# A change to a kernel

A Trainium2 kernel in raw Bass. Each change is traced through the code before it is run; then its result is given, and at the end why.

## The inputs

From the reference program:

~~~python
kernel_name = 'mk_seq_preln_d2_jaxref_r8_cf7c97'
~~~

The reference program's inputs, by name, type and shape:

~~~text
L0_attn_hidden_states: float32 [1, 1024, 512]
L0_attn_in_proj_w: float32 [10304, 512]
L0_attn_conv_weight: float32 [6144, 4]
L0_attn_conv_bias: float32 [6144]
L0_attn_dt_bias: float32 [64]
L0_attn_A_log: float32 [64]
L0_attn_D: float32 [64]
L0_attn_norm_weight: float32 [4096]
L0_attn_out_proj_w: float32 [512, 4096]
L0_ffn_gate_qweight: int32 [64, 1376]
L0_ffn_gate_scales: float32 [4, 1376]
L0_ffn_gate_qzeros: int32 [4, 172]
L0_ffn_gate_g_idx: int32 [512]
L0_ffn_up_qweight: int32 [64, 1376]
L0_ffn_up_scales: float32 [4, 1376]
L0_ffn_up_qzeros: int32 [4, 172]
L0_ffn_up_g_idx: int32 [512]
L0_ffn_down_qweight: int32 [172, 512]
L0_ffn_down_scales: float32 [10, 512]
L0_ffn_down_qzeros: int32 [10, 64]
L0_ffn_down_g_idx: int32 [1376]
L1_attn_Wq: float32 [512, 16, 32]
L1_attn_bq: float32 [16, 32]
L1_attn_Wk: float32 [512, 16, 8]
L1_attn_bk: float32 [16, 8]
L1_attn_Wv: float32 [512, 16, 8]
L1_attn_bv: float32 [16, 8]
L1_ffn_W_base: float32 [512, 512]
L1_ffn_b_base: float32 [512]
L1_ffn_W_router: float32 [8, 512]
L1_ffn_A: float32 [8, 16, 512]
L1_ffn_B: float32 [8, 512, 16]
~~~

## The kernel

This version passes the check below. Parts that the changes do not touch are left out, as marked.

~~~python
from contextlib import ExitStack
import numpy as np
import concourse.bass as bass
from concourse import mybir
F32 = mybir.dt.float32
F32R = mybir.dt.float32r
BF16 = mybir.dt.bfloat16
I32 = mybir.dt.int32
U32 = mybir.dt.uint32
ALU = mybir.AluOpType
ACT = mybir.ActivationFunctionType
AX = mybir.AxisListType
P = 128
L = 1024
D = 512
KT = D // P
HALF = L // 2
NC = L // P
CH = NC // 2
H = 64
# ... lines 21 to 23 left out
GW = HG * HD
NS = 128
TAPS = 4
TILES = GW // P + 2
TB, TC = TILES - 2, TILES - 1
WT = TILES + KT + GW // P
RAW = 4
EPS = 1e-5
LOG_FLOOR = -87.0
# ... lines 33 to 46 left out
def wait(eng, sem, count):
    if isinstance(count, int) and count <= 0:
        return
    eng.wait_ge(sem, count)
# ... lines 51 to 59 left out
def mixer(nc, io, ctx, x_res, ident, mean_var2, rstd2, q_prep):
# ... lines 61 to 64 left out
    def sem(name):
        return ctx.enter_context(nc.semaphore(name))
# ... lines 67 to 71 left out
    conv_w = sb("conv_taps", [P, G, TILES, TAPS + 1])
    norm_w = sb("norm_scale", [P, G, GW // P])
    pre = sb("pre", [P, 2, HALF + TAPS - 1])
    halo = sb("halo", [P, TILES, TAPS - 1])
# ... lines 76 to 96 left out
    dt_t = sb("dt_t", [P, NC, H])
    dtw_t = sb("dtw_t", [P, NC, H])
# ... lines 99 to 102 left out
    tri = sb("tri_mask", [P, P])
    d_b = sb("d_b", [P, H])
    head_c = sb("head_consts", [P, 4])
    stats = sb("stats", [P, NC, 6])
    mean_var = sb("mean_var", [P, NC, 2])
    rstd = sb("rstd", [P, NC])
    m_half = sb("m_half", [P, 1])
    ss = sb("ss", [P, 2])
    ssv = sb("ssv", [P, 2])
    g_rstd = sb("g_rstd", [P, 2])
    xnt = xs
    p_tile, p_gate, p_d0, p_d1 = pb("p_tile"), pb("p_gate"), pb("p_d0"), pb("p_d1")
    p_x, p_in, p_y, p_gb = pb("p_x"), pb("p_in"), pb("p_y"), pb("p_gb")
    parts = nc.dram_tensor("cum_parts", [G, PART, HG, L], BF16, kind="Internal").ap()
    w_rows = io["w"].rearrange("n p c -> (n p) c")
    s_x = [sem(f"s_x{i}") for i in range(NC)]
    s_ident, s_const = sem("s_ident"), sem("s_const")
    s_halved = sem("s_halved")
    s_raw = [sem(f"s_raw{i}") for i in range(RAW)]
    s_dl = [sem("s_dl0"), sem("s_dl1")]
    s_parts = sem("s_parts")
# ... lines 124 to 130 stand in the diff
        sem(f"pe_{k}") for k in ("xt", "gb", "d", "prj", "gate", "zt", "out", "inter", "intra", "stn"))
    s_xs, s_e, s_cin, s_th, s_tg, s_zhi, s_ss, s_whi = (
        sem(f"act_{k}") for k in ("xs", "e", "cin", "th", "tg", "zhi", "ss", "whi"))
    s_head = sem("ve_head")
    s_gm, s_m, s_halo, s_tap, s_xc, s_sg, s_zlo, s_res, s_t, s_y, s_z, s_stu, s_v, s_wloo = (
        sem(f"ve_{k}") for k in ("gm", "m", "halo", "tap", "xc", "sg", "zlo", "res", "t", "y", "z",
                                 "stu", "v", "wloo"))
    s_xdt, s_xw, s_xd, s_std, s_txd, s_rs, s_wlo = (
        sem(f"pool_{k}") for k in ("xdt", "xw", "xd", "std", "txd", "rs", "wlo"))
    MADE_IN = [(0, 1), (2, 3), (4,), (5,)]
    SPLIT_IN = {1: (0, 1), 2: (2, 3), 3: (4,), 4: (5,), 7: (6, 7, 8, 9)}
    LAST = NC * G - 1
    VE_LO = [TILES, TILES + 1] + list(range(TILES + KT, WT))
    POOL_LO = [w for w in range(WT) if w not in VE_LO]
    def lo_count(g, w):
        if w < 0:
            g, w = g - 1, w + WT
        tiles, s = (VE_LO, s_wloo) if w in VE_LO else (POOL_LO, s_wlo)
        return s, g * len(tiles) + tiles.index(w) + 1
    def half_cols(hf):
        return slice(hf * HALF, (hf + 1) * HALF)
    def conv_tiles(g, last, c):
        def made(c):
            if last and c >= CH:
                return []
            half = 2 * g + c // CH + 1
            return [(half * TILES + j, g + c // CH, j, 1 - c // CH) for j in MADE_IN[c % CH]]
        return (made(c - 1)[1:] if c % CH else []), made(c)
# ... lines 159 to 163 left out
    t_v, t_a, t_dt, t_r, t_rem = (xbc[:, j, HALF:L] for j in range(5))
    def by_half(a):
        return a[:].rearrange("p (a c) h -> p a c h", a=2)
    def transposed(p):
        return p[:].rearrange("p (c a h) -> p a c h", c=CH, a=2)
    t_e, t_cum = em[:, 0, 0:HALF], em[:, 1, 0:HALF]
    t_w = y[:, 0, :]
    t_parts = [x[:, 0:GW // 2].bitcast(BF16) for x in (x_dt, x_w, x_d)]
# ... lines 172 to 174 left out
    q_zero = pre[:, 0, 0:NSC + NSD].bitcast(I32)
    q_zero4 = pre[:, 0, GRP:GRP + NSC + NSD].bitcast(I32)
    q_zero1 = pre[:, 0, 2 * GRP:2 * GRP + (NSC + NSD) // 2].bitcast(BF16)
    q_index = pre[:, 1, 0:NGI + NGD].bitcast(I32)
    q_index_f = pre[:, 1, GRP:GRP + NGI + NGD]
    q_shift = pre[:, 1, 2 * GRP:2 * GRP + 1].bitcast(I32)
    block = ctx.enter_context(nc.Block())
    @block.sync
    def _(sp):
        for c in range(NC):
# ... lines 185 to 187 left out
            if c == 3:
                sp.dma_start(head_c[:, 0:2], io["head_c"]).then_inc(s_const, 16)
# ... lines 190 to 194 left out
        for i in range(2):
            sp.dma_start(d_lhs[:, i, :], io["d_lhs"]).then_inc(s_dconst, 16)
            sp.dma_start(d_rhs[:, i, :], io["d_rhs"]).then_inc(s_dconst, 16)
        def load_w(g, w):
            row = at(sp, (g * WT + w) * P)
            before = w - RAW if w >= RAW else w + (WT - 1 - w) // RAW * RAW - WT
            split, count = lo_count(g, before)
            wait(sp, split, at(sp, count))
            sp.dma_start(w_raw[:, w % RAW, :], w_rows[bass.ds(row, P), :]).then_inc(s_raw[w % RAW], 16)
        def load_d(g, c):
            n = g * NC + c
            lhs_row, rhs_row = at(sp, g * PART * HG), at(sp, g * PART)
            wait(sp, s_d, n - 1)
            cs = slice(c * P, (c + 1) * P)
            sp.dma_start(d_lhs[PART:PART + PART * HG, c % 2, :],
                         parts.rearrange("g k h t -> (g k h) t")[bass.ds(lhs_row, PART * HG), cs])\
                .then_inc(s_dl[c % 2], 16)
            sp.dma_start(d_rhs[0:PART, c % 2, :].rearrange("k (h t) -> k h t", h=HG),
                         parts.rearrange("g k h t -> (g k) h t")[bass.ds(rhs_row, PART), :, cs])\
                .then_inc(s_dl[c % 2], 16)
# ... lines 215 to 221 stand in the diff
        sp.wait_ge(s_parts, 16 * PART * 2)
        sp.wait_ge(s_dconst, 64)
        load_d(0, 0)
        load_d(0, 1)
        def group(g, last):
            for c in range(NC):
                if c + 2 < NC:
                    load_d(g, c + 2)
                elif not last:
                    load_d(g + 1, c + 2 - NC)
                if not last:
                    for w in {0: (0, 1, 2, 3), 1: (4, 5), 2: (6, 7), 4: (8, 9)}.get(c, ()):
                        load_w(g + 1, w)
                if last and c == CH:
                    sp.wait_ge(s_xc, 2 * G * TILES)
                    sp.wait_ge(s_tap, 2 * G * TILES * TAPS)
                    for dst, k in ((q_raw, "q_scales"), (q_zero, "q_zeros"), (q_index, "q_index"), (q_shift, "z_shift")):
                        sp.dma_start(dst, io[k]).then_inc(s_q_in, 16)
        def out_weights(g):
            for w in range(TILES + KT, WT):
# ... lines 242 to 259 left out
    def _(pool):
        def group(g, last):
            for c in range(NC):
                n = g * NC + c
                st = g * (NC - 1) + c
                if c > 0:
                    pool.wait_ge(s_stu, n)
                    pool.tensor_tensor(by_head(state_dec[:]), by_head(state[:]), heads(ETOT, c), ALU.mult)\
# ... lines 268 to 272 left out
                pool.tensor_tensor(by_head(x_w[:]), by_head(xs[:, c % 2, :]), heads(DTW, c), ALU.mult)\
                    .then_inc(s_xw, 1)
                wait(pool, s_intra, n)
                pool.tensor_tensor(by_head(x_dt[:]), by_head(xs[:, c % 2, :]), heads(DT, c), ALU.mult)\
# ... lines 277 to 280 left out
                pool.tensor_tensor(by_head(x_d[:]), by_head(xs[:, c % 2, :]),
                                   d_g[:].unsqueeze(2).broadcast_to([P, HG, HD]), ALU.mult)\
                    .then_inc(s_xd, 1)
                splits = () if last else SPLIT_IN.get(c, ())
                for w in splits:
                    if w in POOL_LO:
                        w_rest(g + 1, w)
                if c > 0:
                    pool.wait_ge(s_t, st)
                    pool.wait_ge(s_xd, n + 1)
                    pool.tensor_tensor(y[:, c % 2, :], y[:, c % 2, :], x_d[:], ALU.add).then_inc(s_txd, 1)
        def rstd_of(chunks, count):
            n = chunks.stop - chunks.start
            pool.wait_ge(l2_var, count)
            pool.tensor_tensor(rstd2[:, chunks], rstd2[:, chunks], m_half[:].broadcast_to([P, n]), ALU.pow)\
                .then_inc(l2_rs, 1)
        def norm(m, slot):
            pool.wait_ge(s_v, m + 1)
            pool.tensor_tensor(g_rstd[:, slot:slot + 1], ssv[:, slot:slot + 1], m_half[:], ALU.pow).then_inc(s_rs, 1)
        def w_rest(g, w):
            n = g * WT + w
            pool.wait_ge(s_whi, n + 1)
            pool.tensor_tensor(w_lo[:, w, :], w_raw[:, w % RAW, :], w_hi[:, w, :].bitcast(F32), ALU.subtract)\
                .then_inc(s_wlo, 1)
        pool.memset(m_half[:], -0.5).then_inc(ln_rs, 1)
        pool.wait_ge(ln_rs, 1)
# ... lines 307 to 313 stand in the diff
        with pool.Fori(1, G - 1) as g:
            group(g, False)
        group(G - 1, True)
        norm(LAST, (NC - 1) % 2)
        rstd_of(slice(0, NC - 1), NC)
        rstd_of(slice(NC - 1, NC), NC + 2)
    @block.scalar
    def _(act):
        def w_round(g, w):
            n = g * WT + w
            act.wait_ge(s_raw[w % RAW], 16 * (g * len(range(w % RAW, WT, RAW)) + w // RAW + 1))
            if w < TILES + KT:
                act.activation(w_hi[:, w, :], w_raw[:, w % RAW, :], ACT.Copy).then_inc(s_whi, 1)
            else:
                k = w - TILES - KT
                act.activation(w_hi[:, w, :], w_raw[:, w % RAW, :], ACT.Copy, scale=norm_w[:, bass.ds(g, 1), k])\
                    .then_inc(s_whi, 1)
        def tile_in(T, g, j, bank=0):
# ... lines 332 to 339 stand in the diff
            act.wait_ge(s_tap, TAPS * (T + 1))
            act.activation(conv_th[:, j % 2, :], conv[:, j % 2, :], ACT.Tanh).then_inc(s_th, 1)
        def z_round(m):
            act.wait_ge(s_zt, m + 1)
            act.activation(zt_hi[:].rearrange("p k t -> p (k t)"), p_in[:], ACT.Copy).then_inc(s_zhi, 1)
        def gate_tanh(m):
            act.wait_ge(s_gate, m + 1)
            wait(act, s_sg, m)
            act.activation(gate_th[:], p_gate[:], ACT.Tanh, scale=0.5).then_inc(s_tg, 1)
        def group(g, last):
            for c in range(NC):
                n = g * NC + c
                first = isinstance(g, int) and n == 0
                left, made = conv_tiles(g, last, c)
                splits = () if last else SPLIT_IN.get(c, ())
                for T, tg, j, _ in left:
                    tile_in(T, tg, j)
                act.wait_ge(s_xt, n + 1)
                wait(act, s_xd, n - 1)
                act.activation(xs[:, c % 2, :], p_x[:], ACT.Copy).then_inc(s_xs, 1)
# ... lines 360 to 363 left out
                for k, p in enumerate((p_d0, p_d1)):
                    act.activation(em[:, c % 2, k * 512:(k + 1) * 512], p[:], ACT.Exp).then_inc(s_e, 1)
                for T, tg, j, _ in left:
                    tile_tanh(T, j)
# ... lines 368 to 371 left out
                for T, tg, j, _ in made[:1]:
                    tile_in(T, tg, j)
                    if not left:
                        tile_tanh(T, j)
# ... lines 376 to 383 left out
                    .then_inc(s_ss, 1)
                if left:
                    for T, tg, j, _ in made[:1]:
                        tile_tanh(T, j)
                if not (last and c == NC - 1):
                    gate_tanh(n + 1)
                if c == 0:
                    w_round(g, TILES + KT + 2)
                    w_round(g, TILES + KT + 3)
        for c in range(NC):
            act.wait_ge(ln_tr, c + 1)
            act.activation(xn_hi[:, :, c * P:(c + 1) * P], (p_x, p_in)[c % 2][:].rearrange("p (k t) -> p k t", k=KT),
                           ACT.Copy).then_inc(ln_hi, 1)
            if c >= CH:
                w_round(0, c - CH)
        act.wait_ge(s_halved, 2)
        act.wait_ge(dt_ve, 4)
        act.activation(t_e, t_v, ACT.Abs).then_inc(dt_ac, 1)
        act.wait_ge(dt_ac, 1)
        act.activation(t_e, t_e, ACT.Exp, scale=-1.0).then_inc(dt_ac, 1)
        act.activation(head_c[:, 3:4], head_c[:, 1:2], ACT.Exp).then_inc(dt_ac, 1)
        act.wait_ge(dt_ve, 5)
        act.activation(t_r, t_w, ACT.Ln).then_inc(dt_ac, 1)
        w_round(0, 4)
        w_round(0, 5)
        tile_in(0, 0, 0, 0)
        tile_in(1, 0, 1, 1)
        for w in range(TILES, TILES + KT):
            w_round(0, w)
        act.wait_ge(dt_tp, 4)
        act.activation(by_half(ecum_t), transposed(p_y), ACT.Exp).then_inc(dt_ac, 1)
        act.activation(by_half(dtw_t), transposed(p_gb), ACT.Exp).then_inc(dt_ac, 1)
        act.activation(by_half(etot_t), transposed(p_d0), ACT.Exp).then_inc(dt_ac, 1)
        for j in range(TILES):
            tile_tanh(j, j)
            if j + 2 < TILES:
                tile_in(j + 2, 0, j + 2, j % 2)
        gate_tanh(0)
        group(0, False)
        with act.Fori(1, G - 1) as g:
            group(g, False)
        group(G - 1, True)
        z_round(LAST)
    @block.vector
    def _(ve):
        def first_tap(T, g, j, hf):
            s = j % 2
            wait(ve, s_tap, TAPS * (T - 1))
            if hf == 0:
                ve.memset(pre[:, s, 0:TAPS - 1], 0.0).then_inc(s_halo, 1)
            else:
                ve.tensor_copy(pre[:, s, 0:TAPS - 1], halo[:, j, :]).then_inc(s_halo, 1)
            ve.wait_ge(s_cin, 2 * (T + 1))
            ve.wait_ge(s_halo, T + 1)
            tap(T, g, j, 0)
        def tap(T, g, j, k):
            s = j % 2
            wait(ve, s_tap, TAPS * T + k)
            ve.scalar_tensor_tensor(out=conv[:, s, :], in0=pre[:, s, k:k + HALF],
                                    scalar=conv_w[:, bass.ds(g, 1), j, k],
                                    in1=conv[:, s, :], op0=ALU.mult, op1=ALU.add).then_inc(s_tap, 1)
        def second_tap(T, g, j, hf):
            tap(T, g, j, 1)
        def last_tap(T, g, j, hf):
            tap(T, g, j, 2)
            ve.tensor_copy(halo[:, j, :], pre[:, j % 2, HALF:HALF + TAPS - 1]).then_inc(s_tap, 1)
        def silu(T, g, j, hf):
            ve.wait_ge(s_th, T + 1)
            ve.scalar_tensor_tensor(out=xbc[:, j, half_cols(hf)], in0=conv_th[:, j % 2, :], scalar=1.0,
                                    in1=conv[:, j % 2, :], op0=ALU.add, op1=ALU.mult).then_inc(s_xc, 1)
        def variance(m, slot):
            ve.wait_ge(s_ss, m + 1)
            wait(ve, s_rs, m - 1)
            ve.tensor_scalar(ssv[:, slot:slot + 1], ss[:, slot:slot + 1], 1.0 / GW, EPS, ALU.mult, ALU.add)\
                .then_inc(s_v, 1)
        def z_rest(m):
            ve.wait_ge(s_zhi, m + 1)
            ve.tensor_tensor(zt_lo[:].rearrange("p k t -> p (k t)"), p_in[:],
                             zt_hi[:].rearrange("p k t -> p (k t)").bitcast(F32), ALU.subtract).then_inc(s_zlo, 1)
        def residual(m, c):
# ... lines 464 to 466 left out
            ve.scalar_tensor_tensor(out=x_res[:, c, :], in0=p_y[:], scalar=g_rstd[:, c % 2:c % 2 + 1],
                                    in1=x_res[:, c, :], op0=ALU.mult, op1=ALU.add).then_inc(s_res, 1)
        def gate_silu(m):
            ve.wait_ge(s_tg, m + 1)
            wait(ve, s_z, m)
            ve.scalar_tensor_tensor(out=gate[:], in0=gate_th[:], scalar=1.0, in1=p_gate[:],
                                    op0=ALU.add, op1=ALU.mult).then_inc(s_sg, 1)
        def w_rest(g, w):
            ve.wait_ge(s_whi, g * WT + w + 1)
            raw, hi, lo = w_raw[:, w % RAW, :], w_hi[:, w, :].bitcast(F32), w_lo[:, w, :]
            if w < TILES + KT:
                ve.tensor_tensor(lo, raw, hi, ALU.subtract).then_inc(s_wloo, 1)
            else:
                ve.scalar_tensor_tensor(out=lo, in0=raw, scalar=norm_w[:, bass.ds(g, 1), w - TILES - KT],
                                        in1=hi, op0=ALU.mult, op1=ALU.subtract).then_inc(s_wloo, 1)
# ... lines 482 to 489 left out
        def small_operands():
# ... lines 491 to 495 left out
            for cols, groups in index:
                ve.tensor_scalar(q_index_f[:, cols], q_index[:, cols], 0.0, float(groups), ALU.is_lt, ALU.mult)\
                    .then_inc(s_q_ve, 1)
            ve.wait_ge(s_q_ve, 4)
            ve.tensor_tensor(q_rest, q_raw, q_parts[0], ALU.subtract).then_inc(s_q_ve, 1)
# ... lines 501 to 508 left out
            ve.tensor_tensor(q_rest, q_rest, q_parts[1], ALU.subtract).then_inc(s_q_ve, 1)
            ve.wait_ge(s_q_ve, 11)
            ve.tensor_copy(q_parts[2], q_rest).then_inc(s_q_ve, 1)
        def group(g, last):
            wait(ve, s_xd, g * NC)
            wait(ve, s_t, g * (NC - 1))
            for k, a in enumerate((dt_t, dtw_t, ecum_t, etot_t)):
                ve.tensor_scalar(head_g[:, k, :, :], a[:, :, bass.ds(g * HG, HG)], 1.0, None, ALU.mult)\
                    .then_inc(s_head, 1)
            ve.tensor_scalar(d_g[:], d_b[:, bass.ds(g * HG, HG)], 1.0, None, ALU.mult).then_inc(s_head, 1)
            for c in range(NC):
# ... lines 520 to 529 left out
                ve.tensor_tensor(gm[:], p_gb[:, 0:P], tri[:], ALU.mult).then_inc(s_gm, 1)
# ... lines 531 to 534 left out
                for k in range(2):
                    ve.wait_ge(s_e, 2 * n + k + 1)
                    m = em[:, c % 2, k * 512:(k + 1) * 512].rearrange("p (h t) -> p h t", h=HG // 2)
                    ve.tensor_tensor(m, m, gm[:].unsqueeze(1).broadcast_to([P, HG // 2, P]), ALU.mult)\
# ... lines 539 to 544 left out
                else:
                    for w in SPLIT_IN.get(c, ()):
                        if w in VE_LO:
                            w_rest(g + 1, w)
# ... lines 549 to 563 left out
                if c > 0:
# ... lines 565 to 568 left out
                    ve.tensor_tensor(by_head(y[:, c % 2, :]), by_head(p_in[:]), heads(ECUM, c), ALU.mult)\
# ... lines 570 to 583 left out
                if c == 0:
                    w_rest(g, TILES + KT)
                    w_rest(g, TILES + KT + 1)
# ... lines 587 to 598 left out
                ve.tensor_tensor(z[:], y[:, c % 2, :], gate[:], ALU.mult).then_inc(s_z, 1)
# ... lines 600 to 605 left out
                if c == 0:
                    w_rest(g, TILES + KT + 2)
                    w_rest(g, TILES + KT + 3)
        def ln_rest(c):
            ve.wait_ge(ln_hi, c + 1)
            ve.tensor_tensor(xn_lo[:, :, c * P:(c + 1) * P], (p_x, p_in)[c % 2][:].rearrange("p (k t) -> p k t", k=KT),
                             xn_hi[:, :, c * P:(c + 1) * P].bitcast(F32), ALU.subtract).then_inc(ln_lo, 1)
        for c in range(NC + 3):
            if c < NC:
                ve.wait_ge(s_x[c], 16)
                ve.bn_stats(stats[:, c, :], x_res[:, c, :]).then_inc(ln_st, 1)
            if 2 <= c < NC + 2:
                ve.wait_ge(ln_rs, c)
                wait(ve, ln_tr, c - 3)
                ve.tensor_scalar(xnt[:, c % 2, :], x_res[:, c - 2, :], mean_var[:, c - 2, 0:1],
                                 rstd[:, c - 2:c - 1], ALU.subtract, ALU.mult).then_inc(ln_xn, 1)
            if c < NC:
                ve.wait_ge(ln_st, c + 1)
                ve.bn_aggr(mean_var[:, c, :], stats[:, c, :]).then_inc(ln_var, 1)
            if 3 <= c:
                ln_rest(c - 3)
            if c < NC:
                ve.wait_ge(ln_var, 2 * c + 1)
                ve.tensor_scalar(rstd[:, c:c + 1], mean_var[:, c, 1:2], EPS, None, ALU.add).then_inc(ln_var, 1)
            if c == CH:
                ve.wait_ge(s_const, 16 * 6)
                ve.tensor_scalar(conv_w[:], conv_w[:], 0.5, None, ALU.mult).then_inc(s_halved, 1)
                ve.tensor_scalar(norm_w[:], norm_w[:], 0.5, None, ALU.mult).then_inc(s_halved, 1)
            if c == CH + 1:
                ve.tensor_copy(w_hi[:, WT - 1, :], z[:]).then_inc(dt_ve, 1)
                ve.memset(t_mask, 1.0).then_inc(dt_ve, 1)
                ve.wait_ge(dt_ve, 2)
                ve.tensor_tensor(w_lo[:, WT - 1, :], z[:], w_hi[:, WT - 1, :].bitcast(F32), ALU.subtract)\
                    .then_inc(s_split_dt, 1)
                ve.memset(t_mask[:, 0:HALF:P], 0.0).then_inc(s_split_dt, 1)
        for a in range(2):
            rows = slice(a * H, (a + 1) * H)
            ve.wait_ge(dt_mm, a + 1)
            ve.tensor_scalar(t_v[rows], (p_d0, p_d1)[a][rows, :], head_c[rows, 0:1], None, ALU.add)\
                .then_inc(dt_ve, 1)
        ve.wait_ge(dt_ac, 2)
# ... lines 647 to 679 stand in the diff
        last_tap(0, 0, 0, 0)
        ve.wait_ge(dt_tp, 4)
        ve.tensor_copy(by_half(dt_t), transposed(p_gate)).then_inc(dt_ve, 1)
        w_rest(0, TILES)
        w_rest(0, TILES + 1)
        for j in range(TILES):
            if j + 1 < TILES:
                first_tap(j + 1, 0, j + 1, 0)
                second_tap(j + 1, 0, j + 1, 0)
            silu(j, 0, j, 0)
# ... lines 690 to 698 stand in the diff
            group(g, False)
        group(G - 1, True)
        variance(LAST, (NC - 1) % 2)
        z_rest(LAST)
        row_stats(G - 1, NC - 2)
        variance_of(slice(0, NC - 1))
        residual(LAST, NC - 1)
        row_stats(G - 1, NC - 1)
        variance_of(slice(NC - 1, NC))
    @block.tensor
    def _(pe):
        def conv_tile(T, g, j, hf, bank=None):
            wait(pe, s_cin, 2 * T if bank is None else 2 * (T - 1))
            if hf == 0:
                pe.wait_ge(s_whi, g * WT + j + 1)
                pe.wait_ge(*lo_count(g, j))
            three_pass(pe, (p_d1 if bank else p_tile)[:],
                       lambda k: (w_hi[:, j, k * P:(k + 1) * P], w_lo[:, j, k * P:(k + 1) * P]),
                       lambda k: (xn_hi[:, k, half_cols(hf)], xn_lo[:, k, half_cols(hf)]), KT).then_inc(s_prj, 1)
        def z_transpose(m):
            pe.wait_ge(s_z, m + 1)
# ... lines 720 to 723 left out
            wait(pe, s_sg, m)
            cs = slice(c * P, (c + 1) * P)
            three_pass(pe, p_gate[:], lambda k: (xn_hi[:, k, cs], xn_lo[:, k, cs]),
                       lambda k: (w_hi[:, TILES + k, :], w_lo[:, TILES + k, :]), KT).then_inc(s_gate, 1)
        def next_gate(g, last, n, c):
            if c + 1 < NC:
                gate_product(n + 1, c + 1)
            elif not last:
                pe.wait_ge(s_whi, (g + 1) * WT + TILES + KT)
                pe.wait_ge(*lo_count(g + 1, TILES + 1))
                pe.wait_ge(*lo_count(g + 1, TILES + KT - 1))
                gate_product(n + 1, 0)
        def out_product(m):
            pe.wait_ge(s_zlo, m + 1)
            three_pass(pe, p_y[:], lambda k: (zt_hi[:, k, :], zt_lo[:, k, :]),
                       lambda k: (w_hi[:, TILES + KT + k, :], w_lo[:, TILES + KT + k, :]), GW // P).then_inc(s_out, 1)
        def group(g, last):
            for c in range(NC):
                n = g * NC + c
                first = isinstance(g, int) and n == 0
# ... lines 744 to 750 stand in the diff
                mm.then_inc(s_xt, 1)
# ... lines 752 to 757 stand in the diff
                wait(pe, s_e, 2 * n)
                for k, p in enumerate((p_d0, p_d1)):
                    mm = pe.matmul(p[:], d_lhs[:, c % 2, :], d_rhs[:, c % 2, k * 512:(k + 1) * 512],
                                   start=True, stop=True)
                mm.then_inc(s_d, 1)
                for tile in made[:1]:
                    conv_tile(*tile)
                if not made:
                    next_gate(g, last, n, c)
                if c == 1:
                    pe.wait_ge(s_whi, (g + 1) * WT)
                    pe.wait_ge(*lo_count(g, WT - 1))
                if not first:
                    out_product(n - 1)
                if c > 0:
                    pe.wait_ge(s_stu, n)
                    pe.wait_ge(s_zlo, n)
                    pe.matmul(p_in[:], xbc[:, TC, cs], state[:], start=True, stop=True).then_inc(s_inter, 1)
                pe.wait_ge(s_gm, 2 * (n + 1))
                pe.wait_ge(s_xw, n + 1)
# ... lines 778 to 783 left out
                    mm = pe.matmul(p_y[:, h * HD:(h + 1) * HD], em[:, c % 2, h * P:(h + 1) * P],
                                   x_dt[:, h * HD:(h + 1) * HD], start=True, stop=True)
                mm.then_inc(s_intra, 1)
                if made:
                    next_gate(g, last, n, c)
                for tile in made[1:]:
                    conv_tile(*tile)
        pe.wait_ge(s_ident, 16)
        for c in range(NC):
            pe.wait_ge(ln_xn, c + 1)
            wait(pe, ln_lo, c - 1)
            for k in range(KT):
                mm = pe.transpose((p_x, p_in)[c % 2][:, k * P:(k + 1) * P], xnt[:, c % 2, k * P:(k + 1) * P], ident[:])
            mm.then_inc(ln_tr, 1)
        pe.wait_ge(s_split_dt, 1)
        for a in range(2):
            pe.wait_ge(ln_lo, CH * (a + 1))
            three_pass(pe, (p_d0, p_d1)[a][:],
                       lambda k: (w_hi[:, WT - 1, k * P:(k + 1) * P], w_lo[:, WT - 1, k * P:(k + 1) * P]),
                       lambda k: (xn_hi[:, k, half_cols(a)], xn_lo[:, k, half_cols(a)]), KT).then_inc(dt_mm, 1)
# ... lines 804 to 810 stand in the diff
                    else t_cum[:, (b + 1) * P - 1:(b + 1) * P].broadcast_to([P, P])
                mm = pe.transpose(dst[:, b * P:(b + 1) * P], rows_c, ident[:])
# ... lines 813 to 819 stand in the diff
        gate_product(0, 0)
        group(0, False)
        with pe.Fori(1, G - 1) as g:
            group(g, False)
        group(G - 1, True)
        z_transpose(LAST)
        out_product(LAST)
def swiglu_up(nc, io, ctx, x_res, h, wd_hi, wd_lo, ident, mean_var, rstd, q_prep):
    def sb(name, shape, dt=F32):
        return ctx.enter_context(nc.sbuf_tensor(name, shape, dt))
    def pb(name):
        return ctx.enter_context(nc.psum_tensor(name, [P, 512], F32))
    def sem(name):
        return ctx.enter_context(nc.semaphore(name))
    xn_hi = sb("f_xn_hi", [P, KT, L], F32R)
    xn_lo = sb("f_xn_lo", [P, KT, L], F32R)
    q = sb("q_words", [P, 3, 512], I32)
    q4 = sb("q4", [P, 2, 512], I32)
    wz = sb("wz", [P, 2, 512])
    wf = sb("wf", [P, 2, 512])
# ... lines 840 to 857 left out
    f_zero = sem("f_zero")
    f_gu, f_d, f_shift, f_scales, f_scales_d, f_hot = (
        sem(f"f_{k}") for k in ("gu", "d", "shift", "scales", "scales_d", "hot"))
    ln_xn, ln_tr, ln_hi, ln_lo = (sem(f"fln_{k}") for k in "abcd")
    s_q = [sem(f"f_q{m}") for m in range(3)]
    s_dq, s_g, s_u = (sem(f"f_pe_{k}") for k in ("dq", "g", "u"))
    s_unp, s_wz, s_wf, s_ga, s_h = (sem(f"f_ve_{k}") for k in ("unp", "wz", "wf", "ga", "h"))
    s_hi, s_th, s_lo, s_lod = sem("f_act_hi"), sem("f_act_th"), sem("f_pool_lo"), sem("f_ve_lod")
# ... lines 866 to 911 left out
    def _(pool):
        def rest(t, m, slot):
            pool.wait_ge(s_hi, 3 * t + m + 1)
            pool.tensor_tensor(w_lo[:, m, :], wf[:, slot, :], w_hi[:, m, :].bitcast(F32), ALU.subtract)\
# ... lines 916 to 918 left out
        rest(0, 0, 0)
        rest(0, 1, 1)
        def tile(t, odd):
            if not is_last(t):
                rest(t + 1, 0, 1 - odd)
                rest(t + 1, 1, odd)
        both_tiles(pool, tile)
    @block.scalar
    def _(act):
        def round_w(t, m, slot):
            u = 3 * t + m
            act.wait_ge(s_wf, u + 1)
            if m < 2:
                wait(act, (s_g, s_u)[m], 2 * t)
            act.activation(dest(wd_hi, w_hi, t, m), wf[:, slot, :], ACT.Copy).then_inc(s_hi, 1)
        def tanh(t, hf):
            act.wait_ge(s_g, 2 * t + hf + 1)
            wait(act, s_ga, 2 * t + hf - 1)
            act.activation(g_th[:, hf, :], p_g[hf][:], ACT.Tanh, scale=0.5).then_inc(s_th, 1)
        for c in range(NC):
# ... lines 939 to 945 stand in the diff
            round_w(t, 2, odd)
            tanh(t, 0)
            tanh(t, 1)
            if not is_last(t):
                round_w(t + 1, 0, 1 - odd)
                round_w(t + 1, 1, odd)
        both_tiles(act, tile)
    @block.vector
    def _(ve):
        def dequant(t, m, slot):
            u = 3 * t + m
            ve.wait_ge(s_q[m], 16 * (t + 1))
            wait(ve, s_wz, u - 1)
            ve.tensor_scalar(q4[:, slot, :], q[:, m, :], shift[:, 0:1], 15, ALU.logical_shift_right,
                             ALU.bitwise_and).then_inc(s_unp, 1)
            ve.wait_ge(s_dq, u + 1)
            ve.wait_ge(s_unp, u + 1)
            wait(ve, s_wf, u - 1)
            ve.tensor_tensor(wz[:, slot, :], q4[:, slot, :], p_z[slot][:], ALU.subtract).then_inc(s_wz, 1)
            ve.wait_ge(s_wz, u + 1)
            if m == 1:
                wait(ve, s_lod, t)
            else:
                wait(ve, s_lo, 2 * t + m // 2)
            ve.tensor_tensor(wf[:, slot, :], wz[:, slot, :], p_s[slot][:], ALU.mult).then_inc(s_wf, 1)
        def norm_rows(c):
            wait(ve, ln_tr, c - 1)
            ve.tensor_scalar(rows[:, c % 2, :], x_res[:, c, :], mean_var[:, c, 0:1], rstd[:, c:c + 1],
                             ALU.subtract, ALU.mult).then_inc(ln_xn, 1)
        def norm_rest(c):
            ve.wait_ge(ln_hi, c + 1)
            ve.tensor_tensor(xn_lo[:, :, c * P:(c + 1) * P], p_n[c][:].rearrange("p (k t) -> p k t", k=KT),
# ... lines 978 to 997 stand in the diff
        one_hot(gi_d0, hot_d[0:PART * GD, 0:L], 1)
        one_hot(gi_d1, hot_d[0:PART * GD, L:NI], 1)
        def gate(t, hf):
            ve.wait_ge(s_th, 2 * t + hf + 1)
            wait(ve, s_h, 2 * t + hf - 1)
            ve.scalar_tensor_tensor(out=g_act[:, hf, :], in0=g_th[:, hf, :], scalar=1.0, in1=p_g[hf][:],
                                    op0=ALU.add, op1=ALU.mult).then_inc(s_ga, 1)
        def down_rest(t, slot):
            ve.wait_ge(s_hi, 3 * t + 3)
            ve.tensor_tensor(wd_lo[:, bass.ds(t, 1), :].rearrange("p a n -> p (a n)"), wf[:, slot, :],
                             dest(wd_hi, w_hi, t, 2).bitcast(F32), ALU.subtract).then_inc(s_lod, 1)
        def inner(t, hf):
            ve.wait_ge(s_u, 2 * t + hf + 1)
            ve.wait_ge(s_ga, 2 * t + hf + 1)
            ve.scalar_tensor_tensor(out=h[:, bass.ds(t, 1), half_of(hf)].rearrange("p a t -> p (a t)"),
                                    in0=g_act[:, hf, :], scalar=0.5, in1=p_u[hf][:],
                                    op0=ALU.mult, op1=ALU.mult).then_inc(s_h, 1)
        def tile(t, odd):
            dequant(t, 2, odd)
            gate(t, 0)
# ... lines 1018 to 1027 left out
    def _(pe):
# ... lines 1029 to 1053 left out
        def transpose_rows(c):
            pe.wait_ge(ln_xn, c + 1)
            if c >= CH:
# ... lines 1057 to 1060 left out
        for c in range(CH):
            transpose_rows(c)
        pe.wait_ge(f_hot, 1)
# ... lines 1064 to 1066 left out
        for c in range(CH, NC):
# ... lines 1068 to 1071 left out
        pe.wait_ge(f_hot, 3)
# ... lines 1073 to 1099 left out
def token_tiles(nc, io, ctx, x_res, h, wd_hi, wd_lo, ident):
# ... lines 1101 to 1104 left out
    def sem(name):
        return ctx.enter_context(nc.semaphore(name))
# ... lines 1107 to 1140 left out
    w_in = [sem(f"t_in{k}") for k in range(4)]
    w_wb, w_sum, w_hi_s, w_lo_s, w_lo_b, c_pool = (
        sem(f"t_{k}") for k in ("wb", "sum", "whi", "wlo", "wlob", "cpool"))
    s_a, s_t2, s_t3, s_t4, s_b, s_r, s_c, s_dl = (
        sem(f"t_pe_{k}") for k in ("a", "t2", "t3", "t4", "b", "r", "c", "dl"))
    a_h, a_n2, a_n3, a_hw, a_exp, a_rt = (sem(f"t_act_{k}") for k in ("h", "n2", "n3", "hw", "exp", "rt"))
    g_h, g_lo2, g_m1, g_m2, g_rs2, g_rs3, g_xb = (
        sem(f"t_pool_{k}") for k in ("h", "lo2", "m1", "m2", "rs2", "rs3", "xb"))
    v_add, v_ln2, v_n2, v_qkv, v_m1, v_s, v_den, v_att, v_x3, v_ln3, v_n3, v_lo3, v_rt, v_hw, v_lo4, v_fin = (
        sem(f"t_ve_{k}") for k in ("add", "ln2", "n2", "qkv", "m1", "s", "den", "att", "x3", "ln3",
                                   "n3", "lo3", "rt", "hw", "lo4", "fin"))
    s_store = sem("t_store")
# ... lines 1153 to 1156 left out
    def score_product(eng, d0, d1):
# ... lines 1158 to 1161 left out
        return eng.tensor_tensor(o4, q, k, ALU.mult)
    def value_product(eng, d0, d1):
# ... lines 1164 to 1167 left out
        return eng.tensor_tensor(o4, a, v, ALU.mult)
# ... lines 1169 to 1199 left out
    def _(pool):
        pool.memset(m_half[:], -0.5).then_inc(c_pool, 1)
        def h_rest(c):
            pool.wait_ge(a_h, c + 1)
            pool.tensor_tensor(h_lo[:, c % 2, :, :], h[:, :, c * P:(c + 1) * P], h_hi[:, c % 2, :, :].bitcast(F32), ALU.subtract)\
# ... lines 1205 to 1207 left out
        for n, (hi, lo, raw) in enumerate(weights()[:-1]):
            pool.wait_ge(w_hi_s, n + 1)
            pool.tensor_tensor(lo, raw, hi.bitcast(F32), ALU.subtract).then_inc(w_lo_s, 1)
        def step(i):
# ... lines 1212 to 1216 left out
            if live(b):
                pool.wait_ge(a_n2, 2 * (b + 1))
                pool.tensor_tensor(flat(n2_lo[:]), flat(n2_raw[:]), flat(n2_hi[:]).bitcast(F32), ALU.subtract)\
# ... lines 1220 to 1238 left out
    def _(act):
        def h_round(c):
            wait(act, s_a, c - 1)
            act.activation(h_hi[:, c % 2, :, :], h[:, :, c * P:(c + 1) * P], ACT.Copy).then_inc(a_h, 1)
        h_round(0)
        h_round(1)
        for n, (hi, lo, raw) in enumerate(weights()):
# ... lines 1246 to 1253 left out
            act.activation(hi, raw, ACT.Copy).then_inc(w_hi_s, 1)
        def step(i):
# ... lines 1256 to 1258 left out
            if live(b):
# ... lines 1260 to 1264 left out
                act.activation(flat(n2_raw[:]), p_t2[:], ACT.Copy).then_inc(a_n2, 1)
                act.activation(flat(n2_hi[:]), p_t2[:], ACT.Copy).then_inc(a_n2, 1)
            if live(d):
                act.wait_ge(s_t4, d + 1)
                wait(act, s_dl, d)
                act.activation(hw_hi[:], p_t4[:, 0:P], ACT.Copy).then_inc(a_hw, 1)
            if live(c):
                act.wait_ge(s_t3, c + 1)
                wait(act, s_c, c)
                act.activation(flat(n3_hi[:]), p_t3[:], ACT.Copy).then_inc(a_n3, 1)
            if live(c):
                act.wait_ge(v_rt, 8 * c + 2)
                act.activation(rt[:, 0:1], m8[:, 0:1], ACT.Exp, scale=-1.0, bias=m8[:, 1:2]).then_inc(a_rt, 1)
            if live(b):
                act.wait_ge(v_den, 4 * b + 3)
                act.activation(flat(s[:]), flat(s[:]), ACT.Exp, scale=1.0 / float(np.sqrt(DH))).then_inc(a_exp, 1)
        pipeline(step)
    @block.vector
    def _(ve):
# ... lines 1284 to 1294 left out
        def step(i):
            b, c, d = i - 1, i - 2, i - 3
            k = 8 * c
            if live(c):
# ... lines 1299 to 1302 left out
                ve.reciprocal(den[:], den[:]).then_inc(v_att, 1)
# ... lines 1304 to 1307 left out
            if live(d):
                ve.wait_ge(a_hw, d + 1)
                ve.tensor_tensor(hw_lo[:], p_t4[:, 0:P], hw_hi[:].bitcast(F32), ALU.subtract).then_inc(v_lo4, 1)
            if live(c):
                ve.wait_ge(v_att, 3 * (c + 1))
                ve.tensor_tensor(o[:], o[:], den[:].unsqueeze(2).broadcast_to([P, DH, HK]), ALU.mult).then_inc(v_x3, 1)
# ... lines 1314 to 1320 left out
                ve.tensor_scalar(rows3[:], x_tile(c), mv3[:, 0:1], rs3[:, 1:2], ALU.subtract, ALU.mult).then_inc(v_n3, 1)
# ... lines 1322 to 1327 left out
            if live(c):
                ve.wait_ge(a_n3, c + 1)
                ve.tensor_tensor(flat(n3_lo[:]), p_t3[:], flat(n3_hi[:]).bitcast(F32), ALU.subtract).then_inc(v_lo3, 1)
# ... lines 1331 to 1335 left out
            if live(i):
                ve.wait_ge(g_rs2, i + 1)
                wait(ve, s_t2, i)
                ve.tensor_scalar(rows2[:], x_tile(i), mv2[:, 0:1], rs2[:, 1:2], ALU.subtract, ALU.mult).then_inc(v_n2, 1)
# ... lines 1340 to 1354 left out
            if live(b):
# ... lines 1356 to 1361 left out
                ve.tensor_tensor(s[:], s[:], mx[:].unsqueeze(2).broadcast_to([P, DH, DH]), ALU.subtract)\
                    .then_inc(v_den, 1)
            if live(c):
# ... lines 1365 to 1367 left out
                ve.reciprocal(rt[:, 2:3], rt[:, 1:2]).then_inc(v_rt, 1)
                ve.tensor_scalar(w8b[:], expert[:], sel[:, 1:2], rt[:, 0:1], ALU.is_equal, ALU.mult).then_inc(v_rt, 1)
# ... lines 1370 to 1373 left out
                ve.tensor_scalar(w8b[:], w8[:], rt[:, 2:3], LORA_SCALE, ALU.mult, ALU.mult).then_inc(v_hw, 1)
                ve.wait_ge(v_hw, 2 * c + 1)
                ve.tensor_tensor(hw[:].rearrange("p (e r) -> p e r", e=E), p_r[:, 0:ER].rearrange("p (e r) -> p e r", e=E),
                                 w8b[:].unsqueeze(2).broadcast_to([P, E, RANK]), ALU.mult).then_inc(v_hw, 1)
# ... lines 1378 to 1380 left out
        ve.tensor_tensor(lo, raw, hi.bitcast(F32), ALU.subtract).then_inc(w_lo_b, 1)
# ... lines 1382 to 1469 left out
def layouts(v):
# ... lines 1471 to 1489 left out
    io["head_c"] = np.concatenate([hc, hc], axis=0)
# ... lines 1491 to 1531 left out
    io["wb"] = by_row(f["L1_ffn_W_base"].T)
    io["b_base"] = f["L1_ffn_b_base"].reshape(1, -1)
    io["wa"] = by_row(np.concatenate([f["L1_ffn_A"].reshape(ER, D), f["L1_ffn_W_router"]], axis=0).T)
# ... lines 1535 to 1548 left out
~~~

## The check

Each version is built for the chip and then run in the instruction-level simulator with its race detector on. The run must end, and the outputs must be finite and agree with the reference within bounds. A version can fail by a data race, a semaphore race, a deadlock, NaN or inf, wrong values, a read of memory that it has not written, or a refusal by the build. The simulator fills memory that was never written with NaN and refuses most reads of bytes that still belong to an earlier tile.

## Change 1, to the kernel above

~~~diff
--- before.py
+++ after.py
@@ -124,7 +124,7 @@
     s_dconst = sem("s_dconst")
     ln_st, ln_var, ln_rs, ln_xn, ln_tr, ln_hi, ln_lo = (sem(f"ln_{k}") for k in "abcdefg")
     dt_mm, dt_ve, dt_ac, dt_tp = (sem(f"dt_{k}") for k in ("mm", "ve", "ac", "tp"))
-    s_split_dt = sem("s_split_dt")
+    s_split_dt, dt_pool = sem("s_split_dt"), sem("dt_pool")
     s_q_in, s_q_ve, s_q_out = sem("s_q_in"), sem("s_q_ve"), sem("s_q_out")
     l2_st, l2_var, l2_rs = (sem(f"l2_{k}") for k in ("st", "var", "rs"))
     s_xt, s_gb, s_d, s_prj, s_gate, s_zt, s_out, s_inter, s_intra, s_stn = (
@@ -215,7 +215,7 @@
         for w in range(TILES + KT):
             load_w(0, w)
         for k in range(PART):
-            wait(sp, dt_ve, 13 + k)
+            wait(sp, dt_ve, 12 + k)
             for a in range(2):
                 sp.dma_start(parts[:, k, :, a * HALF:(a + 1) * HALF], t_parts[k][a * H:(a + 1) * H, :])\
                     .then_inc(s_parts, 16)
@@ -307,7 +307,11 @@
         for c in range(NC):
             pool.wait_ge(ln_var, 2 * (c + 1))
             pool.tensor_tensor(rstd[:, c:c + 1], rstd[:, c:c + 1], m_half[:], ALU.pow).then_inc(ln_rs, 1)
-        for w in POOL_LO:
+        for w in POOL_LO[:4]:
+            w_rest(0, w)
+        pool.wait_ge(dt_ve, 8)
+        pool.tensor_tensor(t_dt, t_dt, t_w, ALU.divide).then_inc(dt_pool, 1)
+        for w in POOL_LO[4:]:
             w_rest(0, w)
         pool.wait_ge(s_parts, 16 * PART * 2)
         group(0, False)
@@ -332,8 +336,9 @@
             p = (p_tile, p_d1)[bank]
             s = j % 2
             act.wait_ge(s_prj, T + 1)
+            wait(act, s_tap, TAPS * (T - 1))
+            act.activation(pre[:, s, TAPS - 1:], p[:], ACT.Copy).then_inc(s_cin, 1)
             wait(act, s_xc, T - 1)
-            act.activation(pre[:, s, TAPS - 1:], p[:], ACT.Copy).then_inc(s_cin, 1)
             act.activation(conv[:, s, :], p[:], ACT.Identity, bias=conv_w[:, bass.ds(g, 1), j, TAPS],
                            scale=conv_w[:, bass.ds(g, 1), j, TAPS - 1]).then_inc(s_cin, 1)
         def tile_tanh(T, j):
@@ -647,33 +652,30 @@
         ve.tensor_scalar(t_w, t_e, 1.0, None, ALU.add).then_inc(dt_ve, 1)
         ve.wait_ge(dt_ve, 5)
         ve.tensor_scalar(t_dt, t_w, -1.0, None, ALU.add).then_inc(dt_ve, 1)
-        ve.reciprocal(t_rem, t_w).then_inc(dt_ve, 1)
+        ve.tensor_scalar(t_v, t_v, 0.0, None, ALU.max).then_inc(dt_ve, 1)
         ve.wait_ge(dt_ve, 7)
         ve.tensor_tensor(t_dt, t_e, t_dt, ALU.subtract).then_inc(dt_ve, 1)
-        ve.wait_ge(dt_ve, 8)
-        ve.tensor_tensor(t_dt, t_dt, t_rem, ALU.mult).then_inc(dt_ve, 1)
-        ve.wait_ge(dt_ve, 9)
+        ve.wait_ge(dt_pool, 1)
         ve.wait_ge(dt_ac, 4)
         ve.tensor_tensor(t_dt, t_dt, t_r, ALU.add).then_inc(dt_ve, 1)
-        ve.tensor_scalar(t_v, t_v, 0.0, None, ALU.max).then_inc(dt_ve, 1)
-        ve.wait_ge(dt_ve, 11)
+        ve.tensor_scalar(head_c[:, 2:3], head_c[:, 3:4], -1.0, None, ALU.mult).then_inc(dt_ve, 1)
+        ve.wait_ge(dt_ve, 10)
         ve.tensor_tensor(t_dt, t_dt, t_v, ALU.add).then_inc(ln_st, 1)
-        ve.tensor_scalar(head_c[:, 2:3], head_c[:, 3:4], -1.0, None, ALU.mult).then_inc(ln_st, 1)
+        ve.wait_ge(ln_st, NC + 1)
+        ve.tensor_scalar(t_a, t_dt, head_c[:, 2:3], LOG_FLOOR, ALU.mult, ALU.max).then_inc(ln_st, 1)
         ve.wait_ge(ln_st, NC + 2)
-        ve.tensor_scalar(t_a, t_dt, head_c[:, 2:3], LOG_FLOOR, ALU.mult, ALU.max).then_inc(ln_st, 1)
-        ve.wait_ge(ln_st, NC + 3)
         ve.wait_ge(s_split_dt, 2)
         ve.tensor_tensor_scan(t_cum, t_mask, t_a, 0.0, ALU.mult, ALU.add).then_inc(ln_st, 1)
-        ve.wait_ge(ln_st, NC + 4)
+        ve.wait_ge(ln_st, NC + 3)
         cum_c = t_cum.rearrange("p (c t) -> p c t", t=P)
         ve.tensor_tensor(t_rem.rearrange("p (c t) -> p c t", t=P), cum_c[:, :, P - 1:P].broadcast_to([P, CH, P]),
                          cum_c, ALU.subtract).then_inc(dt_ve, 1)
         ve.tensor_copy(t_parts[0], t_cum).then_inc(dt_ve, 1)
+        ve.wait_ge(dt_ve, 12)
+        ve.tensor_tensor(t_r, t_cum, t_parts[0], ALU.subtract).then_inc(ln_st, 1)
+        ve.wait_ge(ln_st, NC + 4)
+        ve.tensor_copy(t_parts[1], t_r).then_inc(dt_ve, 1)
         ve.wait_ge(dt_ve, 13)
-        ve.tensor_tensor(t_r, t_cum, t_parts[0], ALU.subtract).then_inc(ln_st, 1)
-        ve.wait_ge(ln_st, NC + 5)
-        ve.tensor_copy(t_parts[1], t_r).then_inc(dt_ve, 1)
-        ve.wait_ge(dt_ve, 14)
         ve.tensor_tensor(t_parts[2], t_r, t_parts[1], ALU.subtract).then_inc(dt_ve, 1)
         first_tap(0, 0, 0, 0)
         second_tap(0, 0, 0, 0)
@@ -690,9 +692,9 @@
             if j + 1 < TILES:
                 last_tap(j + 1, 0, j + 1, 0)
         ve.wait_ge(dt_ac, 7)
+        ve.wait_ge(dt_ve, 15)
+        ve.tensor_tensor(dtw_t[:], dtw_t[:], dt_t[:], ALU.mult).then_inc(dt_ve, 1)
         ve.wait_ge(dt_ve, 16)
-        ve.tensor_tensor(dtw_t[:], dtw_t[:], dt_t[:], ALU.mult).then_inc(dt_ve, 1)
-        ve.wait_ge(dt_ve, 17)
         gate_silu(0)
         group(0, False)
         with ve.Fori(1, G - 1) as g:
@@ -744,7 +746,7 @@
                 left, made = conv_tiles(g, last, c)
                 cs = slice(c * P, (c + 1) * P)
                 if c % CH == 0:
-                    pe.wait_ge(s_xc, (2 * g + c // CH + 1) * TILES)
+                    pe.wait_ge(s_xc, (2 * g + c // CH + 1) * TILES - 2)
                 wait(pe, s_stu, n)
                 for j in range(GW // P):
                     mm = pe.transpose(p_x[:, j * P:(j + 1) * P], xbc[:, j, cs], ident[:])
@@ -752,6 +754,8 @@
                 if not first:
                     z_transpose(n - 1)
                 wait(pe, s_gm, 2 * n)
+                if c % CH == 0:
+                    pe.wait_ge(s_xc, (2 * g + c // CH + 1) * TILES)
                 pe.transpose(p_gb[:, P:2 * P], xbc[:, TB, cs], ident[:])
                 pe.matmul(p_gb[:, 0:P], xbc[:, TB, cs], xbc[:, TC, cs], start=True, stop=True).then_inc(s_gb, 1)
                 pe.wait_ge(s_dl[c % 2], 32 * (g * (NC // 2) + c // 2 + 1))
@@ -804,7 +808,7 @@
         conv_tile(0, 0, 0, 0)
         pe.wait_ge(dt_ve, 4)
         conv_tile(1, 0, 1, 0, 1)
-        pe.wait_ge(dt_ve, 12)
+        pe.wait_ge(dt_ve, 11)
         for src, dst in ((t_dt, p_gate), (t_cum, p_y), (t_rem, p_gb), (None, p_d0)):
             for b in range(CH):
                 rows_c = src[:, b * P:(b + 1) * P] if src is not None \
@@ -813,7 +817,7 @@
             mm.then_inc(dt_tp, 1)
         for j in range(2, TILES):
             conv_tile(j, 0, j, 0, j % 2)
-        pe.wait_ge(dt_ve, 16)
+        pe.wait_ge(dt_ve, 15)
         pe.wait_ge(s_whi, TILES + KT)
         pe.wait_ge(*lo_count(0, TILES + 1))
         pe.wait_ge(*lo_count(0, TILES + KT - 1))
@@ -939,7 +943,7 @@
             act.wait_ge(ln_tr, c + 1)
             act.activation(xn_hi[:, :, c * P:(c + 1) * P], p_n[c][:].rearrange("p (k t) -> p k t", k=KT),
                            ACT.Copy).then_inc(ln_hi, 1)
-            if c == CH + 1:
+            if c == CH:
                 round_w(0, 0, 0)
         round_w(0, 1, 1)
         def tile(t, odd):
@@ -978,20 +982,23 @@
                              xn_hi[:, :, c * P:(c + 1) * P].bitcast(F32), ALU.subtract).then_inc(ln_lo, 1)
         def one_hot(index, hot, col):
             ve.tensor_scalar(hot, index, row_of[0:hot.shape[0], col:col + 1], None, ALU.is_equal).then_inc(f_hot, 1)
-        def norm_chunks(c0, c1):
-            for c in range(c0, c1 + 2):
-                if c < c1:
-                    norm_rows(c)
-                if c >= c0 + 2:
-                    norm_rest(c - 2)
-        norm_chunks(0, CH)
+        for c in range(CH + 2):
+            if c < CH:
+                norm_rows(c)
+            if c >= 2:
+                norm_rest(c - 2)
         ve.wait_ge(f_gu, 32)
         one_hot(gi_gu, hot_gu[:], 0)
-        norm_chunks(CH, CH + 2)
+        norm_rows(CH)
         ve.wait_ge(f_shift, 16)
-        ve.wait_ge(f_hot, 1)
         dequant(0, 0, 0)
-        norm_chunks(CH + 2, NC)
+        norm_rows(CH + 1)
+        norm_rest(CH)
+        norm_rest(CH + 1)
+        norm_rows(CH + 2)
+        norm_rows(CH + 3)
+        norm_rest(CH + 2)
+        norm_rest(CH + 3)
         dequant(0, 1, 1)
         ve.wait_ge(f_d, 32)
         ve.wait_ge(f_zero, 3)
~~~

### Trace

1. The hunks, in order.
 - a: new semaphore `dt_pool`.
 - b: sync waits `dt_ve` 12+k instead of 13+k before storing `t_parts`.
 - c: Pool splits `POOL_LO` and inserts an in-place divide on `t_dt` by `t_w`.
 - d: `tile_in` writes `pre` after an `s_tap` wait; the `s_xc` wait moves in front of the `conv` write only.
 - e: the dt chain on Vector loses the reciprocal and a multiply; its `dt_ve` and `ln_st` counts shift.
 - f: `dtw_t` waits 15 and 16.
 - g: PE waits `s_xc` at 6k-2 before the x transposes, and at 6k before the TB/TC work.
 - h: PE waits `dt_ve` 11 and 15.
 - i: in `swiglu_up`, ACT rounds weight 0 at c == CH.
 - j: Vector moves `dequant(0, 0, 0)` ahead of `norm_rows(CH + 1)` and drops its own `f_hot` wait.

2. Constants: `MADE_IN` names tiles 0 to 5, so TILES = 6, GW // P = 4, KT = 4 (D = 512), WT = 14. `VE_LO` = [6, 7, 10, 11, 12, 13] and `POOL_LO` = [0..5, 8, 9]. NC = 8, CH = 4, TB = 4, TC = 5.

3. Recount of `dt_ve` in the new order: `w_hi` copy 1, mask 2, `t_v` 3 and 4, `t_w` 5, `t_dt` 6, `t_v` max 7, `t_e - t_dt` 8, add of `t_r` 9, `head_c[:, 2:3]` 10, `t_rem` 11, `t_parts[0]` 12, `t_parts[1]` 13, `t_parts[2]` 14, `dt_t` 15, `dtw_t` 16. Sync needs 12, 13, 14, which is `12 + k`. PE's 11 covers `t_rem`; PE's 15 means `p_gate` has been copied out before the next gate product. Vector's 15 and 16 cover `dt_t` and `dtw_t`. All printed waits fit.

4. Recount of `ln_st`: NC from `bn_stats`, `t_dt` NC+1, `t_a` NC+2, scan NC+3, `t_r` NC+4. The waits read NC+1 before `t_a`, NC+2 before the scan, NC+3 before `t_rem` and the first copy, NC+4 before `t_parts[1]`. Each read has its writer's count.

5. Same-engine reads on Vector, since the Trainium skill says a DRAIN does not make a read after write safe there. `t_dt` at 8 reads value 6 behind `wait_ge(dt_ve, 7)`. The add at 9 reads Pool's result behind `wait_ge(dt_pool, 1)` and `t_r` behind `dt_ac` 4. The `t_v` add reads values 7 and 9 behind `wait_ge(dt_ve, 10)`. `t_a` reads `head_c[:, 2:3]`, increment 10, already waited for. `head_c[:, 3:4]` is `dt_ac` 3, below 4.

6. Does the earlier max on `t_v` overtake ACT's Abs? ACT does Abs (`dt_ac` 1) and waits for it, then Exp (2). Vector passed `ve.wait_ge(dt_ac, 2)` before `t_w`, so Abs has read `t_v`.

7. Pool's divide: `wait_ge(dt_ve, 8)` covers `t_w` (5) and `t_dt` (8). Both are SBUF fp32 [128, 512], with no PSUM operand. Each Q7 core reads only its own 16 partitions, and no preceding Pool output is read. The later overwrite of `t_w`, which is `y[:, 0, :]`, and of `t_dt` by the half-1 silu are Vector instructions behind `dt_pool`; ACT's Ln read of `t_w` is behind `dt_ac` 4. The value is the same correction, (e - (w - 1)) / w, formerly through a reciprocal. The Trainium skill does not list divide for GPSIMD; Pool already runs `ALU.pow` through the same call, which does not prove divide.

8. Can Pool's new wait close a cycle? Before it, Pool runs rests 0 to 3, which need `s_whi` 1 to 4; ACT produces these in its layer-norm loop from loads 0 to 3, which have no earlier occupant. Vector reaches 8 through `dt_mm` 2 and `dt_ac` 2. PE issues both dt products before `conv_tile(0, ...)`, and ACT issues Abs and Exp before `w_round(0, 4)`. After the divide Pool does weights 4, 5, 8, 9. Vector's chain to 15 includes `last_tap(0)`, which needs tiles 0 and 1 only; their rests are among the first four. ACT's rounds of 4 and 5 need loads that wait for rests 0 and 1. No cycle appears.

9. Does the early `pre` write at tile T hit unread data? Slot j % 2 equals T's parity because TILES is even. Its last readers are the three taps and the halo copy of T-2; these are four increments per tile, and `tap` waits `TAPS * T + k`, so tiles stay in order. `s_tap >= 4(T-1)` says tiles 0 to T-2 are finished, halo copy included. T = 0 and 1 wait for nothing; T = 2 waits 4; T = 6 waits 20. Vector's `pre[:, s, 0:TAPS-1]` write covers other columns.

10. `conv` keeps its guard: `wait(act, s_xc, T - 1)` now stands just before that write, so silu T-2 has read it. The first `s_cin` increment comes sooner, but PE asks for 2T (or 2(T-1)) and `first_tap` for 2(T+1), both whole pairs from an in-order ACT queue. The old wait implied the new one, because silu follows the taps through tanh, so nothing stricter was added.

11. PE at c = 0, g = 0: 1*6-2 = 4, so silu 0 to 3 are complete. The transposes read `xbc[:, j, cs]` for j < 4. The TB transpose and TB/TC product stand after the count 6 wait. At c = 4 the counts are 10 and 12; the last group's second half gives 12G-2 and 12G. `z_transpose` between them reads no TB or TC. This is a split of one wait, with each part in front of its own reads.

12. `swiglu_up`: the new Vector order is rows 4, dequant 0, rows 5, rest 4, rest 5, rows 6, rows 7, rest 6, rest 7, dequant 1. Apart from dequant 0 it is the old order. ACT at c = 4 posts `ln_hi` 5, then waits `s_wf` 1, which comes from dequant 0 without needing `ln_hi`. Then c = 5 needs rows 5, issued after dequant 0. Rows 6 needs `ln_tr` 5 and rows 7 needs 6; both can be reached.

13. Could `dequant(0, 0, 0)` block on `s_dq` 1? PE passes `f_hot` 1 after its first four transposes and before the loop over c >= CH; `one_hot(gi_gu, ...)` precedes dequant 0. Where the first product stands, in lines 1064-1066 or 1068-1071, is left out. Only a product placed after `transpose_rows(5)` would hang; the printed `f_hot` 1 wait right before lines 1064-1066 suits a product there.

14. The dropped `f_hot` wait on Vector guarded no read in dequant: dequant reads `q`, `shift`, `p_z`, `p_s`, and the `q4` and `wz` that it wrote itself. The reader of `hot_gu` is PE, with its own wait. ACT's earlier `round_w(0, 0, 0)` still waits `s_wf` 1, and Pool's rest still waits `s_hi`.

15. Weighing: no printed line leaves a read or overwrite without its count, and no cycle was found. The riskiest new access is Pool's in-place `t_dt`, closed by `wait_ge(dt_ve, 8)` and `wait_ge(dt_pool, 1)`. What remains open is the unseen place of PE's first dequant product (a hang) and divide on Pool (a refusal). The forecast is that it passes.

Verdict before the run: it passes the check (chance of passing: 83 in 100).

### Result

The version was refused by the build.

~~~text
AssertionError: tensor_tensor on nc.gpsimd: divide with in0 dt.float32, in1 dt.float32 and out dt.float32 has no Pool-engine datapath: with a floating-point out the Pool engine runs only pow, or add, subtract and mult on floating-point inputs (neuron-cc: NCC_IBIR766 "the Pool engine only supports pow/add/subtract/mult for float TensorTensor", or NCC_IXCG966 / NCC_IXCG083 when in0 is a 32- or 64-bit integer); use nc.vector.tensor_tensor
  line 1553, in kernel: program(nc, io)
  line 1468, in program: mixer(nc, io, ctx, x_res, ident, mean_var, rstd, q_prep)
  line 259, in mixer: @block.gpsimd
  line 313, in _: pool.tensor_tensor(t_dt, t_dt, t_w, ALU.divide).then_inc(dt_pool, 1)
~~~

## Trying a fix

Steps 7 and 15 left divide on Pool open as a refusal, and the build refused line 313: `t_dt`, `t_w` and the output are float32, and Pool runs only pow, add, subtract and mult there. Vector must supply the reciprocal, so that Pool can keep its step as a mult.

~~~diff
--- before.py
+++ after.py
@@ -311,5 +311,6 @@
             w_rest(0, w)
         pool.wait_ge(dt_ve, 8)
-        pool.tensor_tensor(t_dt, t_dt, t_w, ALU.divide).then_inc(dt_pool, 1)
+        pool.wait_ge(dt_pool, 1)
+        pool.tensor_tensor(t_dt, t_dt, t_rem, ALU.mult).then_inc(dt_pool, 1)
         for w in POOL_LO[4:]:
             w_rest(0, w)
@@ -653,8 +654,9 @@
         ve.wait_ge(dt_ve, 5)
         ve.tensor_scalar(t_dt, t_w, -1.0, None, ALU.add).then_inc(dt_ve, 1)
+        ve.reciprocal(t_rem, t_w).then_inc(dt_pool, 1)
         ve.tensor_scalar(t_v, t_v, 0.0, None, ALU.max).then_inc(dt_ve, 1)
         ve.wait_ge(dt_ve, 7)
         ve.tensor_tensor(t_dt, t_e, t_dt, ALU.subtract).then_inc(dt_ve, 1)
-        ve.wait_ge(dt_pool, 1)
+        ve.wait_ge(dt_pool, 2)
         ve.wait_ge(dt_ac, 4)
         ve.tensor_tensor(t_dt, t_dt, t_r, ALU.add).then_inc(dt_ve, 1)
~~~

Pool now runs a float32 mult, which the message allows. The reciprocal stands behind `dt_ve` 5 and posts `dt_pool` 1; Pool waits for it and posts 2, for which Vector waits before the add and before it rewrites `t_rem`. The counts of `dt_ve` stay as they were, and the reciprocal waits for nothing from Pool. The arithmetic is that of the passing kernel. What remains is a second fault behind the refusal, such as the unseen place of the first dequant product. Chance of passing: 84 in 100.

The patched version passed the check.

The run confirms that the build accepts Pool's mult and that values and order hold in the simulator; the patched version was not run on a chip. It cures the fault for the check and keeps Pool's in-place step, but puts the reciprocal back on Vector. "Vector must supply the reciprocal" is too strong: it names the one cure that was tried here.

## Why change 1 failed

The deciding rule comes from the message: an ALU operation must be one that the engine runs for the operands' dtypes, whatever waits surround it. Before the change the printed Pool `tensor_tensor` calls used only `ALU.pow`, `ALU.mult`, `ALU.add` and `ALU.subtract`, and the division stood on Vector as `ve.reciprocal(t_rem, t_w)` followed by a multiply.

On a chip. The build refuses this version, so no program exists and nothing reaches a chip.

The trace in hindsight. Step 7 went wrong. It noted that running `ALU.pow` "does not prove divide", yet the trace went on to waits and bytes; step 15 kept the refusal only as an open remainder and forecast a pass. Legality of the new ALU operation on its engine was thus left unproved and counted as acceptable. The printed code gave a warning, not a proof, since no printed Pool call of the passing kernel divides.

The recounts in steps 3 and 4 hold: `dt_ve` ends at 16 and the scan makes `ln_st` NC+3. The hang left open in step 13 is not a second fault: the repair does not touch those `swiglu_up` lines, and the patched version passed.

To carry over. When a change moves an elementwise step to Pool, check the ALU operation itself against what Pool accepts for that dtype before tracing its waits: by the message, a floating-point-output `tensor_tensor` there is limited to pow, or to add, subtract and mult on floating-point inputs, so a divide is refused.
